# Sharing one-hot construction between the Scalar and Vector engines, computing layer 1 in transposed form, and interleaving the MLP tail with the pair products

A Trainium2 kernel in raw Bass, reviewed for correctness before it was run.

## The reference

~~~python
import numpy as np
import jax
import jax.numpy as jnp
def _softmax(x, axis=-1):
    return jax.nn.softmax(x, axis=axis)
def _gelu(x):
    return jax.nn.gelu(x, approximate=True)
def _silu(x):
    return jax.nn.silu(x)
def _sigmoid(x):
    return jax.nn.sigmoid(x)
def _layernorm(x, axis=-1, eps=1e-05):
    m = jnp.mean(x, axis=axis, keepdims=True)
    v = jnp.var(x, axis=axis, keepdims=True)
    return (x - m) / jnp.sqrt(v + eps)
def _scatter_add(tgt, idx, src, axis=0):
    return tgt.at[idx].add(src)
def _segment_sum(src, seg, n):
    return jax.ops.segment_sum(src, seg, n)
kernel_name = 'mk_dlrm_tower_d1_rec_r8_20a897'
def setup_inputs(seed: int=0):
    np.random.seed(seed)
    _w = jnp.asarray
    def _rec_inputs():
        import jax
        import jax.numpy as jnp
        _tk = jax.random.key(seed)
        ids = jnp.stack([jax.random.randint(jax.random.fold_in(_tk, 200 + f), (512,), 0, v, jnp.int32) for f, v in enumerate([12500, 1250, 125000, 12500, 1250, 1000, 12500, 1250, 1250, 12500, 12500, 1000, 1000, 1000, 1250, 12500, 1250, 12500, 12500, 1250, 1000, 1250, 1250, 1250, 1000, 1000])], axis=1)
        tbl_0 = 0.05 * jax.random.normal(jax.random.fold_in(_tk, 500 + 0), (12500, 128), jnp.float32)
        tbl_1 = 0.05 * jax.random.normal(jax.random.fold_in(_tk, 500 + 1), (1250, 128), jnp.float32)
        tbl_2 = 0.05 * jax.random.normal(jax.random.fold_in(_tk, 500 + 2), (125000, 128), jnp.float32)
        tbl_3 = 0.05 * jax.random.normal(jax.random.fold_in(_tk, 500 + 3), (12500, 128), jnp.float32)
        tbl_4 = 0.05 * jax.random.normal(jax.random.fold_in(_tk, 500 + 4), (1250, 128), jnp.float32)
        tbl_5 = 0.05 * jax.random.normal(jax.random.fold_in(_tk, 500 + 5), (1000, 128), jnp.float32)
        tbl_6 = 0.05 * jax.random.normal(jax.random.fold_in(_tk, 500 + 6), (12500, 128), jnp.float32)
        tbl_7 = 0.05 * jax.random.normal(jax.random.fold_in(_tk, 500 + 7), (1250, 128), jnp.float32)
        tbl_8 = 0.05 * jax.random.normal(jax.random.fold_in(_tk, 500 + 8), (1250, 128), jnp.float32)
        tbl_9 = 0.05 * jax.random.normal(jax.random.fold_in(_tk, 500 + 9), (12500, 128), jnp.float32)
        tbl_10 = 0.05 * jax.random.normal(jax.random.fold_in(_tk, 500 + 10), (12500, 128), jnp.float32)
        tbl_11 = 0.05 * jax.random.normal(jax.random.fold_in(_tk, 500 + 11), (1000, 128), jnp.float32)
        tbl_12 = 0.05 * jax.random.normal(jax.random.fold_in(_tk, 500 + 12), (1000, 128), jnp.float32)
        tbl_13 = 0.05 * jax.random.normal(jax.random.fold_in(_tk, 500 + 13), (1000, 128), jnp.float32)
        tbl_14 = 0.05 * jax.random.normal(jax.random.fold_in(_tk, 500 + 14), (1250, 128), jnp.float32)
        tbl_15 = 0.05 * jax.random.normal(jax.random.fold_in(_tk, 500 + 15), (12500, 128), jnp.float32)
        tbl_16 = 0.05 * jax.random.normal(jax.random.fold_in(_tk, 500 + 16), (1250, 128), jnp.float32)
        tbl_17 = 0.05 * jax.random.normal(jax.random.fold_in(_tk, 500 + 17), (12500, 128), jnp.float32)
        tbl_18 = 0.05 * jax.random.normal(jax.random.fold_in(_tk, 500 + 18), (12500, 128), jnp.float32)
        tbl_19 = 0.05 * jax.random.normal(jax.random.fold_in(_tk, 500 + 19), (1250, 128), jnp.float32)
        tbl_20 = 0.05 * jax.random.normal(jax.random.fold_in(_tk, 500 + 20), (1000, 128), jnp.float32)
        tbl_21 = 0.05 * jax.random.normal(jax.random.fold_in(_tk, 500 + 21), (1250, 128), jnp.float32)
        tbl_22 = 0.05 * jax.random.normal(jax.random.fold_in(_tk, 500 + 22), (1250, 128), jnp.float32)
        tbl_23 = 0.05 * jax.random.normal(jax.random.fold_in(_tk, 500 + 23), (1250, 128), jnp.float32)
        tbl_24 = 0.05 * jax.random.normal(jax.random.fold_in(_tk, 500 + 24), (1000, 128), jnp.float32)
        tbl_25 = 0.05 * jax.random.normal(jax.random.fold_in(_tk, 500 + 25), (1000, 128), jnp.float32)
        _rk = jax.random.fold_in(_tk, 7)
        r_dense_features = -0.000520686 + 1.00062 * jax.random.normal(jax.random.fold_in(_rk, 101), (512, 128), jnp.float32)
        W_top1 = 0.0405887 * jax.random.normal(jax.random.fold_in(_tk, 801), (607, 512), jnp.float32)
        W_top2 = 0.0441942 * jax.random.normal(jax.random.fold_in(_tk, 802), (512, 256), jnp.float32)
        W_top3 = 0.0625 * jax.random.normal(jax.random.fold_in(_tk, 803), (256, 1), jnp.float32)
        b_top1 = jnp.zeros((512,), jnp.float32)
        b_top2 = jnp.zeros((256,), jnp.float32)
        return (r_dense_features, ids, tbl_0, tbl_1, tbl_2, tbl_3, tbl_4, tbl_5, tbl_6, tbl_7, tbl_8, tbl_9, tbl_10, tbl_11, tbl_12, tbl_13, tbl_14, tbl_15, tbl_16, tbl_17, tbl_18, tbl_19, tbl_20, tbl_21, tbl_22, tbl_23, tbl_24, tbl_25, W_top1, b_top1, W_top2, b_top2, W_top3)
    r_dense_features, ids, tbl_0, tbl_1, tbl_2, tbl_3, tbl_4, tbl_5, tbl_6, tbl_7, tbl_8, tbl_9, tbl_10, tbl_11, tbl_12, tbl_13, tbl_14, tbl_15, tbl_16, tbl_17, tbl_18, tbl_19, tbl_20, tbl_21, tbl_22, tbl_23, tbl_24, tbl_25, W_top1, b_top1, W_top2, b_top2, W_top3 = _rec_inputs()
    def _L0_rec_setup():
        import jax, jax.numpy as jnp
        import numpy as np
        B, F, D = (2048, 26, 128)
        key = jax.random.key(seed)
        k1, k2 = jax.random.split(key)
        dense_features = jax.random.normal(k1, (B, D), dtype=jnp.float32)
        sparse_values = jax.random.normal(k2, (B, F, D), dtype=jnp.float32)
        return {'dense_features': dense_features, 'sparse_values': sparse_values}
    _L0_rec_all = _L0_rec_setup()
    _L0_rec_in = {k: v for k, v in _L0_rec_all.items() if k in ()}
    del _L0_rec_all
    return {'r_dense_features': r_dense_features, 'ids': ids, 'tbl_0': tbl_0, 'tbl_1': tbl_1, 'tbl_2': tbl_2, 'tbl_3': tbl_3, 'tbl_4': tbl_4, 'tbl_5': tbl_5, 'tbl_6': tbl_6, 'tbl_7': tbl_7, 'tbl_8': tbl_8, 'tbl_9': tbl_9, 'tbl_10': tbl_10, 'tbl_11': tbl_11, 'tbl_12': tbl_12, 'tbl_13': tbl_13, 'tbl_14': tbl_14, 'tbl_15': tbl_15, 'tbl_16': tbl_16, 'tbl_17': tbl_17, 'tbl_18': tbl_18, 'tbl_19': tbl_19, 'tbl_20': tbl_20, 'tbl_21': tbl_21, 'tbl_22': tbl_22, 'tbl_23': tbl_23, 'tbl_24': tbl_24, 'tbl_25': tbl_25, 'W_top1': W_top1, 'b_top1': b_top1, 'W_top2': W_top2, 'b_top2': b_top2, 'W_top3': W_top3}
def reference(r_dense_features, ids, tbl_0, tbl_1, tbl_2, tbl_3, tbl_4, tbl_5, tbl_6, tbl_7, tbl_8, tbl_9, tbl_10, tbl_11, tbl_12, tbl_13, tbl_14, tbl_15, tbl_16, tbl_17, tbl_18, tbl_19, tbl_20, tbl_21, tbl_22, tbl_23, tbl_24, tbl_25, W_top1, b_top1, W_top2, b_top2, W_top3):
    import jax
    import jax.numpy as jnp
    def _L0_rec_ref(dense_features, sparse_values):
        import jax, jax.numpy as jnp
        import numpy as np
        B, F, D = (2048, 26, 128)
        sd = jnp.einsum('bfd,bd->bf', sparse_values, dense_features)
        ss = jnp.einsum('bfd,bgd->bfg', sparse_values, sparse_values)
        iu, ju = jnp.triu_indices(F, k=1)
        pairs = ss[:, iu, ju]
        return jnp.concatenate([dense_features, sd, pairs], axis=1)
    e = jnp.stack([tbl_0[ids[:, 0]], tbl_1[ids[:, 1]], tbl_2[ids[:, 2]], tbl_3[ids[:, 3]], tbl_4[ids[:, 4]], tbl_5[ids[:, 5]], tbl_6[ids[:, 6]], tbl_7[ids[:, 7]], tbl_8[ids[:, 8]], tbl_9[ids[:, 9]], tbl_10[ids[:, 10]], tbl_11[ids[:, 11]], tbl_12[ids[:, 12]], tbl_13[ids[:, 13]], tbl_14[ids[:, 14]], tbl_15[ids[:, 15]], tbl_16[ids[:, 16]], tbl_17[ids[:, 17]], tbl_18[ids[:, 18]], tbl_19[ids[:, 19]], tbl_20[ids[:, 20]], tbl_21[ids[:, 21]], tbl_22[ids[:, 22]], tbl_23[ids[:, 23]], tbl_24[ids[:, 24]], tbl_25[ids[:, 25]]], axis=1)
    z = _L0_rec_ref(r_dense_features, e)
    z = z.reshape(z.shape[0], -1)
    h = jnp.concatenate([z, r_dense_features], axis=1)
    h = jnp.maximum(h @ W_top1 + b_top1, 0.0)
    h = jnp.maximum(h @ W_top2 + b_top2, 0.0)
    y = h @ W_top3
    return y
_drawn_inputs = setup_inputs
def setup_inputs(seed=0):
    import zlib
    import numpy as np
    out = dict(_drawn_inputs(seed))
    spreads = {'b_top1': (0.0, 0.1), 'b_top2': (0.0, 0.1)}
    factors = {}
    for name, (base, spread) in spreads.items():
        noise = np.random.default_rng([zlib.crc32(name.encode()), seed]).standard_normal(out[name].shape)
        drawn = base * np.exp(spread * noise) if base else spread * noise
        out[name] = jnp.asarray(drawn.astype(out[name].dtype))
    for name, factor in factors.items():
        out[name] = (out[name] * factor).astype(out[name].dtype)
    return out
~~~

## The kernel before

This version passed the check below.

~~~python
import concourse.bass as bass
from concourse import mybir
from contextlib import ExitStack
P = 128
F = 26
NF = F + 1
SLOT = 32
T = 4
SH = NF // 2
ROWS = NF + SH
ZF = 9
ZT = NF // ZF
ZP = ZF * SH
QB = 4
TABLE_ROWS = [12500, 1250, 125000, 12500, 1250, 1000, 12500, 1250, 1250, 12500, 12500, 1000, 1000, 1000,
              1250, 12500, 1250, 12500, 12500, 1250, 1000, 1250, 1250, 1250, 1000, 1000]
PICKED = sorted(range(F), key=lambda f: TABLE_ROWS[f])[:9]
GATHERED = [f for f in range(F) if f not in PICKED]
NP, NGA = len(PICKED), len(GATHERED)
SLOTS = GATHERED + [F] + PICKED
OP = 125
CH = [TABLE_ROWS[f] // OP for f in PICKED]
MAXCH = max(CH)
RING = 8
NG = -(-(NGA + 1) // QB)
H1, H2 = 512, 256
def dlrm_kernel(nc, x, ids, ids_picked, tables, w_pairs, w_dense, b1, w2, b2, w3, out):
    fp32, fp32r, i32 = mybir.dt.float32, mybir.dt.float32r, mybir.dt.int32
    ALU, ACT = mybir.AluOpType, mybir.ActivationFunctionType
    with ExitStack() as ctx:
        def sb(name, shape, dt=fp32):
            return ctx.enter_context(nc.sbuf_tensor(name, shape, dt))
        def ps(name, shape):
            return ctx.enter_context(nc.psum_tensor(name, shape, fp32))
        def sem(name):
            return ctx.enter_context(nc.semaphore(name))
        idx = sb("idx", [P, T, F], i32)
        rows = sb("rows", [P, 2, NGA, P])
        idp = sb("idp", [OP, 2, T, P], i32)
        key = sb("key", [OP, len(set(CH)), MAXCH])
        keyi = sb("keyi", [OP, len(set(CH)), MAXCH], i32)
        raw = sb("raw", [OP, 2, MAXCH, P])
        hi = sb("hi", [OP, 2, MAXCH, P], fp32r)
        lo = sb("lo", [OP, 2, MAXCH, P], fp32r)
        hot = sb("hot", [OP, RING, T * P], fp32r)
        dense = sb("dense", [P, T, P])
        ET = sb("ET", [P, T, SLOT, P // SLOT, SLOT])
        xT = sb("xT", [P, T, P])
        S = sb("S", [P, 2, NF, SLOT])
        G = sb("G", [P, ROWS, SLOT])
        z = sb("z", [P, 2, NF, SH])
        zT = sb("zT", [P, 2, ZT, P])
        h1 = sb("h1", [P, H1])
        h1T = sb("h1T", [P, H1 // P, P])
        h2 = sb("h2", [P, H2])
        h2w = sb("h2w", [P, H2])
        y = sb("y", [P, T])
        wp = sb("wp", [P, ZT, H1])
        wd = sb("wd", [P, 2, H1])
        wds = sb("wds", [P, H1])
        w2s = sb("w2s", [P, H1 // P, H2])
        b2s = sb("b2s", [P, H2])
        w3s = sb("w3s", [P, H2])
        zero = sb("zero", [P, P])
        ident = sb("ident", [P, P])
        TP = [ps(f"TP{i}", [P, QB, P]) for i in range(2)]
        GP = [ps(f"GP{i}", [P, 2, 512]) for i in range(2)]
        PL = ps("PL", [P, H1])
        PM = ps("PM", [P, 512])
        s_ids, s_x, s_wp, s_wd, s_w2, s_bw = (sem(n) for n in ("s_ids", "s_x", "s_wp", "s_wd", "s_w2", "s_bw"))
        s_gath = [[sem(f"s_gath{t}_{n}") for n in range(NG)] for t in range(T)]
        s_zero = sem("s_zero")
        s_ident = sem("s_ident")
        s_fill = sem("s_fill")
        s_wds = sem("s_wds")
        s_tp = sem("s_tp")
        s_et = [sem("s_et0"), sem("s_et1")]
        s_key = sem("s_key")
        s_raw = [[sem(f"s_raw{b}"), sem(f"s_idp{b}")] for b in range(2)]
        s_hi = sem("s_hi")
        s_lo = sem("s_lo")
        s_hot = sem("s_hot")
        s_used = sem("s_used")
        s_pc = sem("s_pc")
        s_gram = sem("s_gram")
        s_sa = sem("s_sa")
        s_sv = sem("s_sv")
        s_g = sem("s_g")
        s_zp = sem("s_zp")
        s_z = sem("s_z")
        s_zc = sem("s_zc")
        s_l1 = sem("s_l1")
        s_h1 = sem("s_h1")
        s_ht = sem("s_ht")
        s_htc = sem("s_htc")
        s_l2 = sem("s_l2")
        s_h2 = sem("s_h2")
        s_y = sem("s_y")
        s_out = sem("s_out")
        block = ctx.enter_context(nc.Block())
        PB = [PL, PM]
        def slots(n):
            return range(QB * n, min(QB * n + QB, NGA + 1))
        def used(j):
            return sum(CH[:j])
        def owner(i):
            return 0 if i < NP - 1 else i % 2
        def copied(e, i):
            return len([k for k in range(i + 1) if owner(k) == e])
        def circular():
            return bass.AP(G[:, :, :].tensor, G[:, :, :].offset + SLOT,
                           [list(G[:, :, :].ap[0]), [SLOT + 1, NF], [SLOT, SH]])
        @block.sync
        def _(sp):
            sp.dma_start(idx[:, :, :], ids.rearrange("(p t) f -> p t f", t=T)).then_inc(s_ids, 16)
            def load_picked(j):
                if j >= 2:
                    sp.wait_ge(s_lo, j - 1)
                    sp.wait_ge(s_used, used(j - 1))
                sp.dma_start(idp[:, j % 2, :, :].rearrange("k t p -> k (t p)"),
                             ids_picked[j:j + 1, :, :].rearrange("a t p -> a (t p)").to_broadcast([OP, T * P])
                             ).then_inc(s_raw[j % 2][1], 16)
                sp.dma_start(raw[:, j % 2, 0:CH[j], :],
                             tables[PICKED[j]].rearrange("(p c) d -> p c d", p=OP)).then_inc(s_raw[j % 2][0], 16)
            load_picked(0)
            load_picked(1)
            sp.dma_start(dense[:, :, :], x.rearrange("(p t) d -> p t d", t=T)).then_inc(s_x, 16)
            sp.dma_start(wd[:, :, :], w_dense.rearrange("a k n -> k a n")).then_inc(s_wd, 16)
            sp.dma_start(wp[0:ZP, :, :], w_pairs.rearrange("i k n -> k i n")).then_inc(s_wp, 16)
            sp.dma_start(wp[ZP:ZP + 1, ZT - 1, :], b1.rearrange("(a n) -> a n", a=1)).then_inc(s_wp, 16)
            sp.dma_start(w2s[:, :, :], w2.rearrange("(c k) n -> k c n", k=P)).then_inc(s_w2, 16)
            sp.dma_start(b2s[:, :], b2.rearrange("(a n) -> a n", a=1).to_broadcast([P, H2])).then_inc(s_bw, 16)
            sp.dma_start(w3s[:, :], w3.rearrange("n a -> a n").to_broadcast([P, H2])).then_inc(s_bw, 16)
            for j in range(2, NP):
                load_picked(j)
            sp.wait_ge(s_y, T)
            sp.dma_start(out.rearrange("(p t) a -> p (t a)", t=T), y[:, :]).then_inc(s_out, 16)
            sp.wait_ge(s_out, 16)
        @block.gpsimd
        def _(pool):
            nc.gpsimd.memset(zero[:, :], 0.0).then_inc(s_zero, 1)
            pool.wait_ge(s_zero, 1)
            nc.gpsimd.affine_select(out=ident[:, :], in_=zero[:, :], compare_op=ALU.not_equal, fill=1.0,
                                    base=0, pattern=[[-1, P]], channel_multiplier=1).then_inc(s_ident, 1)
            for k, ch in enumerate(sorted(set(CH))):
                nc.gpsimd.iota(keyi[:, k, :], pattern=[[1, MAXCH]], base=0, channel_multiplier=ch).then_inc(s_key, 1)
            pool.wait_ge(s_ids, 16)
            for t in range(T):
                for k, f in enumerate(GATHERED):
                    if t >= 2 and k % QB == 0:
                        pool.wait_ge(s_tp, NG * (t - 2) + k // QB + 1)
                    pool.indirect_dma_start(
                        out=rows[:, t % 2, k, :], out_offset=None, in_=tables[f],
                        in_offset=bass.IndirectOffsetOnAxis(ap=idx[:, t, f:f + 1], axis=0),
                    ).then_inc(s_gath[t][k // QB], 16)
        def copy_features(eng, copy, i):
            t, n = i // NG, i % NG
            eng.wait_ge(s_tp, i + 1)
            fs = slots(n)
            if fs[-1] == NGA:
                copy(xT[:, t, :], TP[i % 2][:, len(fs) - 1, :])
            copy(ET[:, t, :, :, fs[0]:fs[-1] + 1].rearrange("d r q f -> d f q r"),
                 TP[i % 2][:, 0:len(fs), :].rearrange("d f (q r) -> d f q r", r=SLOT)).then_inc(s_et[owner(i)], 1)
        def copy_products(eng, copy, done, t, quadrants):
            if t >= 2:
                eng.wait_ge(s_g, 2 * (t - 1))
            for m in range(4):
                k = 4 * t + m
                eng.wait_ge(s_gram, k + 1)
                for j in quadrants:
                    q = slice(SLOT * j, SLOT * (j + 1))
                    src = GP[k % 2][q, :, 0:16 * NF].rearrange("p b (r c) -> p b r c", r=4)[:, :, :, NF * j:NF * (j + 1)]
                    dst = S[q, t % 2, :, 8 * m:8 * m + 8].rearrange("p g (b r) -> p b r g", b=2)
                    last = copy(dst, src)
                last.then_inc(done, 1)
        @block.scalar
        def _(act):
            def copy(dst, src):
                return nc.scalar.activation(dst, src, ACT.Copy)
            def pairs(t):
                act.wait_ge(s_z, t + 1)
                if t == 0:
                    act.wait_ge(s_fill, 1)
                if t >= 2:
                    act.wait_ge(s_l1, t - 1)
                copy(zT[0:ZP, t % 2, :, :], PM[0:ZP, 0:ZT * P].rearrange("k (i p) -> k i p", i=ZT)).then_inc(s_zc, 1)
            def relu1(t):
                act.wait_ge(s_l1, t + 1)
                if t >= 1:
                    act.wait_ge(s_ht, t)
                nc.scalar.activation(h1[:, :], PL[:, :], ACT.Relu).then_inc(s_h1, 1)
            def split_hi(j):
                act.wait_ge(s_raw[j % 2][0], 16 * (j // 2 + 1))
                if j >= 2:
                    act.wait_ge(s_used, used(j - 1))
                copy(hi[:, j % 2, 0:CH[j], :], raw[:, j % 2, 0:CH[j], :]).then_inc(s_hi, 1)
            def picked(j):
                act.wait_ge(s_used, used(j + 1))
                copy(ET[:, :, :, :, NGA + 1 + j].rearrange("d t r q -> d t q r"),
                     PB[j % 2][:, :].rearrange("d (t q r) -> d t q r", t=T, r=SLOT)).then_inc(s_pc, 1)
            split_hi(0)
            for j in range(NP):
                if j + 1 < NP:
                    split_hi(j + 1)
                if j >= 1:
                    copy_features(act, copy, j - 1)
                picked(j)
            for t in range(T + 1):
                for n in range(NG):
                    i = NG * t + n
                    if t < T and i >= NP - 1 and owner(i) == 0:
                        copy_features(act, copy, i)
                    if t >= 1 and n == 1:
                        pairs(t - 1)
                    if t >= 1 and n == 2:
                        relu1(t - 1)
                if t < T:
                    copy_products(act, copy, s_sa, t, (0, 1))
        @block.vector
        def _(dve):
            def copy(dst, src):
                return nc.vector.tensor_copy(dst, src)
            def swap(t):
                dve.wait_ge(s_sa, 4 * (t + 1))
                dve.wait_ge(s_sv, 4 * (t + 1))
                if t >= 1:
                    dve.wait_ge(s_zp, t)
                nc.vector.transpose(G[:, 0:NF, :], S[:, t % 2, :, :]).then_inc(s_g, 1)
                nc.vector.transpose(G[:, NF:ROWS, :], S[:, t % 2, 0:SH, :]).then_inc(s_g, 1)
                dve.wait_ge(s_g, 2 * (t + 1))
                if t >= 2:
                    dve.wait_ge(s_z, t - 1)
                copy(z[:, t % 2, :, :], circular()).then_inc(s_zp, 1)
            def hidden(t):
                dve.wait_ge(s_ht, t + 1)
                if t >= 1:
                    dve.wait_ge(s_l2, t)
                copy(h1T[:, :, :], PM[:, :].rearrange("k (c p) -> k c p", c=H1 // P)).then_inc(s_htc, 1)
            def score(t):
                dve.wait_ge(s_l2, t + 1)
                if t == 0:
                    dve.wait_ge(s_bw, 32)
                if t >= 1:
                    dve.wait_ge(s_y, t)
                nc.vector.tensor_tensor(h2[:, :], PM[:, 0:H2], b2s[:, :], ALU.add).then_inc(s_h2, 1)
                dve.wait_ge(s_h2, t + 1)
                nc.vector.scalar_tensor_tensor(out=h2w[:, :], in0=h2[:, :], scalar=0.0, in1=w3s[:, :],
                                               op0=ALU.max, op1=ALU.mult,
                                               accum_out=y[:, t:t + 1]).then_inc(s_y, 1)
            def split_lo(j):
                dve.wait_ge(s_hi, j + 1)
                if j >= 2:
                    dve.wait_ge(s_used, used(j - 1))
                nc.vector.tensor_tensor(lo[:, j % 2, 0:CH[j], :], raw[:, j % 2, 0:CH[j], :],
                                        hi[:, j % 2, 0:CH[j], :].bitcast(fp32), ALU.subtract).then_inc(s_lo, 1)
            def one_hot(j):
                dve.wait_ge(s_raw[j % 2][1], 16 * (j // 2 + 1))
                for c in range(CH[j]):
                    q = sum(CH[:j]) + c
                    if q >= RING:
                        dve.wait_ge(s_used, q - RING + 1)
                    nc.vector.tensor_scalar(hot[:, q % RING, :], idp[:, j % 2, :, :].rearrange("k t p -> k (t p)"),
                                            key[:, sorted(set(CH)).index(CH[j]), c:c + 1], None,
                                            ALU.is_equal).then_inc(s_hot, 1)
            nc.vector.memset(zT[:, :, :, :], 1.0).then_inc(s_fill, 1)
            nc.vector.memset(ET[:, :, :, :, NF:SLOT], 0.0).then_inc(s_fill, 1)
            dve.wait_ge(s_key, len(set(CH)))
            copy(key[:, :, :], keyi[:, :, :]).then_inc(s_key, 1)
            dve.wait_ge(s_key, len(set(CH)) + 1)
            for j in range(NP):
                split_lo(j)
                one_hot(j)
            dve.wait_ge(s_wd, 16)
            nc.vector.tensor_tensor(wds[:, :], wd[:, 0, :], wd[:, 1, :], ALU.add).then_inc(s_wds, 1)
            for t in range(T + 1):
                for n in range(NG):
                    i = NG * t + n
                    if t < T and i >= NP - 1 and owner(i) == 1:
                        copy_features(dve, copy, i)
                    if t >= 1 and n == 3:
                        hidden(t - 1)
                    if t >= 1 and n == 4:
                        score(t - 1)
                if t < T:
                    copy_products(dve, copy, s_sv, t, (2, 3))
                    swap(t)
        @block.tensor
        def _(pe):
            def look_up(j):
                if j >= 2:
                    pe.wait_ge(s_pc, j - 1)
                pe.wait_ge(s_lo, j + 1)
                for c in range(CH[j]):
                    q = sum(CH[:j]) + c
                    pe.wait_ge(s_hot, q + 1)
                    nc.tensor.matmul(PB[j % 2][:, :], hi[:, j % 2, c, :], hot[:, q % RING, :],
                                     start=c == 0, stop=False)
                    last = nc.tensor.matmul(PB[j % 2][:, :], lo[:, j % 2, c, :], hot[:, q % RING, :],
                                            start=False, stop=c == CH[j] - 1)
                    last.then_inc(s_used, 1)
            def transposes(i):
                t, n = i // NG, i % NG
                fs = slots(n)
                pe.wait_ge(s_gath[t][n], 16 * len([f for f in fs if f < NGA]))
                if i >= 2:
                    e = owner(i - 2)
                    pe.wait_ge(s_et[e], copied(e, i - 2))
                for k, f in enumerate(fs):
                    src = rows[:, t % 2, f, :] if f < NGA else dense[:, t, :]
                    last = nc.tensor.transpose(TP[i % 2][:, k, :], src, ident[:, :])
                last.then_inc(s_tp, 1)
            def products(t):
                for e in range(2):
                    if copied(e, NG * (t + 1) - 1):
                        pe.wait_ge(s_et[e], copied(e, NG * (t + 1) - 1))
                if t == 0:
                    pe.wait_ge(s_pc, NP)
                    pe.wait_ge(s_fill, 2)
                for m in range(4):
                    k = 4 * t + m
                    if k >= 2:
                        pe.wait_ge(s_sa, k - 1)
                        pe.wait_ge(s_sv, k - 1)
                    for r in range(8 * m, 8 * m + 8):
                        four = ET[:, t, r, :, :]
                        c = 4 * NF * (r % 4)
                        last = nc.tensor.matmul(GP[k % 2][:, (r // 4) % 2, c:c + 4 * NF], four, four[:, :, 0:NF],
                                                start=True, stop=True)
                    last.then_inc(s_gram, 1)
            def pair_transposes(t):
                pe.wait_ge(s_zp, t + 1)
                if t >= 1:
                    pe.wait_ge(s_h2, t)
                for i in range(ZT):
                    last = nc.tensor.transpose(PM[0:ZP, P * i:P * (i + 1)], z[:, t % 2, ZF * i:ZF * (i + 1), :], ident[:, :])
                last.then_inc(s_z, 1)
            def layer1(t):
                if t == 0:
                    pe.wait_ge(s_wds, 1)
                    pe.wait_ge(s_wp, 32)
                if t >= 1:
                    pe.wait_ge(s_h1, t)
                nc.tensor.matmul(PL[:, :], xT[:, t, :], wds[:, :], start=True, stop=False)
                pe.wait_ge(s_zc, t + 1)
                for i in range(ZT):
                    k = ZP + (i == ZT - 1)
                    last = nc.tensor.matmul(PL[:, :], zT[0:k, t % 2, i, :], wp[0:k, i, :],
                                            start=False, stop=i == ZT - 1)
                last.then_inc(s_l1, 1)
            def hidden_transposes(t):
                pe.wait_ge(s_h1, t + 1)
                for c in range(H1 // P):
                    last = nc.tensor.transpose(PM[:, P * c:P * (c + 1)], h1[:, P * c:P * (c + 1)], ident[:, :])
                last.then_inc(s_ht, 1)
            def layer2(t):
                if t == 0:
                    pe.wait_ge(s_w2, 16)
                pe.wait_ge(s_htc, t + 1)
                for c in range(H1 // P):
                    last = nc.tensor.matmul(PM[:, 0:H2], h1T[:, c, :], w2s[:, c, :],
                                            start=c == 0, stop=c == H1 // P - 1)
                last.then_inc(s_l2, 1)
            pe.wait_ge(s_ident, 1)
            pe.wait_ge(s_x, 16)
            for j in range(NP):
                look_up(j)
                if j >= 1:
                    transposes(j - 1)
            for t in range(T + 1):
                for n in range(NG):
                    i = NG * t + n
                    if t < T and i >= NP - 1:
                        transposes(i)
                    if t >= 1 and n == 1:
                        pair_transposes(t - 1)
                    if t >= 1 and n == 2:
                        layer1(t - 1)
                    if t >= 1 and n == 3:
                        hidden_transposes(t - 1)
                    if t >= 1 and n == 4:
                        layer2(t - 1)
                if t < T:
                    products(t)
def pair_rows():
    order = []
    for i in range(NF):
        for s in range(1, SH + 1):
            a, b = sorted((SLOTS[i], SLOTS[(i + s) % NF]))
            if b == F:
                order.append(P + a)
            else:
                order.append(P + F + a * F - a * (a + 1) // 2 + b - a - 1)
    return order
def kernel(**inputs):
    import numpy as np
    import concourse.bacc as bacc
    from concourse import mybir as mb
    from concourse.bass_utils import run_bass_kernel_spmd
    w1 = np.asarray(inputs["W_top1"])
    arrays = {name: np.ascontiguousarray(a) for name, a in inputs.items() if name != "W_top1"}
    arrays["w_pairs"] = np.ascontiguousarray(w1[pair_rows()].reshape(ZT, ZP, H1))
    arrays["w_dense"] = np.ascontiguousarray(np.stack([w1[0:P], w1[-P:]]))
    arrays["ids_picked"] = np.ascontiguousarray(arrays["ids"].reshape(P, T, F)[:, :, PICKED].transpose(2, 1, 0))
    nc = bacc.Bacc("TRN2", target_bir_lowering=False, num_devices=1)
    ap = {name: nc.dram_tensor("in_" + name, a.shape, mb.dt.from_np(a.dtype), kind="ExternalInput").ap()
          for name, a in arrays.items()}
    batch = arrays["ids"].shape[0]
    out = nc.dram_tensor("out_0", (batch, 1), mb.dt.float32, kind="ExternalOutput").ap()
    dlrm_kernel(nc, ap["r_dense_features"], ap["ids"], ap["ids_picked"], [ap[f"tbl_{f}"] for f in range(F)],
                ap["w_pairs"], ap["w_dense"], ap["b_top1"], ap["W_top2"], ap["b_top2"], ap["W_top3"], out)
    r = run_bass_kernel_spmd(nc, [{"in_" + name: a for name, a in arrays.items()}], core_ids=[0])
    return r.results[0]["out_0"]
~~~

## The change

The change takes work off the Vector engine and shortens the tensor engine's critical path. The Scalar engine now builds the first one-hot block of each picked table as relu(1 - |key - id|). It also zero-fills the unused ET slots and issues the first id load. Lookups run all the high-part matmuls before the low-part ones, so they can start before the low split is ready. Layer 1 swaps its operands and produces the hidden activations already transposed, which removes four transposes and a copy per batch tile, and the MLP steps of tile t-1 are placed between the four product groups of tile t.

~~~diff
--- before.py
+++ after.py
@@ -13,16 +13,18 @@
 ZP = ZF * SH
 QB = 4
 TABLE_ROWS = [12500, 1250, 125000, 12500, 1250, 1000, 12500, 1250, 1250, 12500, 12500, 1000, 1000, 1000,
               1250, 12500, 1250, 12500, 12500, 1250, 1000, 1250, 1250, 1250, 1000, 1000]
-PICKED = sorted(range(F), key=lambda f: TABLE_ROWS[f])[:9]
+NP = 9
+PICKED = sorted(range(F), key=lambda f: TABLE_ROWS[f])[:NP]
 GATHERED = [f for f in range(F) if f not in PICKED]
-NP, NGA = len(PICKED), len(GATHERED)
+NGA = len(GATHERED)
 SLOTS = GATHERED + [F] + PICKED
 OP = 125
 CH = [TABLE_ROWS[f] // OP for f in PICKED]
 MAXCH = max(CH)
-RING = 8
+ACT_BLOCKS = 1
+RING = 12
 NG = -(-(NGA + 1) // QB)
 H1, H2 = 512, 256
 def dlrm_kernel(nc, x, ids, ids_picked, tables, w_pairs, w_dense, b1, w2, b2, w3, out):
     fp32, fp32r, i32 = mybir.dt.float32, mybir.dt.float32r, mybir.dt.int32
@@ -41,17 +43,17 @@
         keyi = sb("keyi", [OP, len(set(CH)), MAXCH], i32)
         raw = sb("raw", [OP, 2, MAXCH, P])
         hi = sb("hi", [OP, 2, MAXCH, P], fp32r)
         lo = sb("lo", [OP, 2, MAXCH, P], fp32r)
+        dist = sb("dist", [OP, T * P])
         hot = sb("hot", [OP, RING, T * P], fp32r)
         dense = sb("dense", [P, T, P])
         ET = sb("ET", [P, T, SLOT, P // SLOT, SLOT])
         xT = sb("xT", [P, T, P])
         S = sb("S", [P, 2, NF, SLOT])
         G = sb("G", [P, ROWS, SLOT])
         z = sb("z", [P, 2, NF, SH])
         zT = sb("zT", [P, 2, ZT, P])
-        h1 = sb("h1", [P, H1])
         h1T = sb("h1T", [P, H1 // P, P])
         h2 = sb("h2", [P, H2])
         h2w = sb("h2w", [P, H2])
         y = sb("y", [P, T])
@@ -78,9 +80,10 @@
         s_key = sem("s_key")
         s_raw = [[sem(f"s_raw{b}"), sem(f"s_idp{b}")] for b in range(2)]
         s_hi = sem("s_hi")
         s_lo = sem("s_lo")
-        s_hot = sem("s_hot")
+        s_hot = [sem("s_hot0"), sem("s_hot1")]
+        s_dist = sem("s_dist")
         s_used = sem("s_used")
         s_pc = sem("s_pc")
         s_gram = sem("s_gram")
         s_sa = sem("s_sa")
@@ -90,10 +93,8 @@
         s_z = sem("s_z")
         s_zc = sem("s_zc")
         s_l1 = sem("s_l1")
         s_h1 = sem("s_h1")
-        s_ht = sem("s_ht")
-        s_htc = sem("s_htc")
         s_l2 = sem("s_l2")
         s_h2 = sem("s_h2")
         s_y = sem("s_y")
         s_out = sem("s_out")
@@ -102,27 +103,38 @@
         def slots(n):
             return range(QB * n, min(QB * n + QB, NGA + 1))
         def used(j):
             return sum(CH[:j])
+        def builder(c):
+            return 0 if c < ACT_BLOCKS else 1
+        def built(e, j, c):
+            return sum(len([b for b in range(CH[i]) if builder(b) == e and (i < j or b <= c)]) for i in range(j + 1))
         def owner(i):
-            return 0 if i < NP - 1 else i % 2
+            return 0 if i < NP - 1 else 1 - i % 2
         def copied(e, i):
             return len([k for k in range(i + 1) if owner(k) == e])
+        def kind(j):
+            return sorted(set(CH)).index(CH[j])
+        def banks(t):
+            return range(max(NG * t, NP - 1), NG * (t + 1)) if t < T else ()
         def circular():
             return bass.AP(G[:, :, :].tensor, G[:, :, :].offset + SLOT,
                            [list(G[:, :, :].ap[0]), [SLOT + 1, NF], [SLOT, SH]])
+        def load_ids(queue, j):
+            queue.dma_start(idp[:, j % 2, :, :].rearrange("k t p -> k (t p)"),
+                            ids_picked[j:j + 1, :, :].rearrange("a t p -> a (t p)").to_broadcast([OP, T * P])
+                            ).then_inc(s_raw[j % 2][1], 16)
         @block.sync
         def _(sp):
             sp.dma_start(idx[:, :, :], ids.rearrange("(p t) f -> p t f", t=T)).then_inc(s_ids, 16)
             def load_picked(j):
                 if j >= 2:
                     sp.wait_ge(s_lo, j - 1)
                     sp.wait_ge(s_used, used(j - 1))
-                sp.dma_start(idp[:, j % 2, :, :].rearrange("k t p -> k (t p)"),
-                             ids_picked[j:j + 1, :, :].rearrange("a t p -> a (t p)").to_broadcast([OP, T * P])
-                             ).then_inc(s_raw[j % 2][1], 16)
                 sp.dma_start(raw[:, j % 2, 0:CH[j], :],
                              tables[PICKED[j]].rearrange("(p c) d -> p c d", p=OP)).then_inc(s_raw[j % 2][0], 16)
+                if j >= 1:
+                    load_ids(sp, j)
             load_picked(0)
             load_picked(1)
             sp.dma_start(dense[:, :, :], x.rearrange("(p t) d -> p t d", t=T)).then_inc(s_x, 16)
             sp.dma_start(wd[:, :, :], w_dense.rearrange("a k n -> k a n")).then_inc(s_wd, 16)
@@ -160,20 +172,19 @@
             if fs[-1] == NGA:
                 copy(xT[:, t, :], TP[i % 2][:, len(fs) - 1, :])
             copy(ET[:, t, :, :, fs[0]:fs[-1] + 1].rearrange("d r q f -> d f q r"),
                  TP[i % 2][:, 0:len(fs), :].rearrange("d f (q r) -> d f q r", r=SLOT)).then_inc(s_et[owner(i)], 1)
-        def copy_products(eng, copy, done, t, quadrants):
-            if t >= 2:
+        def copy_products(eng, copy, done, t, m, quadrants):
+            if t >= 2 and m == 0:
                 eng.wait_ge(s_g, 2 * (t - 1))
-            for m in range(4):
-                k = 4 * t + m
-                eng.wait_ge(s_gram, k + 1)
-                for j in quadrants:
-                    q = slice(SLOT * j, SLOT * (j + 1))
-                    src = GP[k % 2][q, :, 0:16 * NF].rearrange("p b (r c) -> p b r c", r=4)[:, :, :, NF * j:NF * (j + 1)]
-                    dst = S[q, t % 2, :, 8 * m:8 * m + 8].rearrange("p g (b r) -> p b r g", b=2)
-                    last = copy(dst, src)
-                last.then_inc(done, 1)
+            k = 4 * t + m
+            eng.wait_ge(s_gram, k + 1)
+            for j in quadrants:
+                q = slice(SLOT * j, SLOT * (j + 1))
+                src = GP[k % 2][q, :, 0:16 * NF].rearrange("p b (r c) -> p b r c", r=4)[:, :, :, NF * j:NF * (j + 1)]
+                dst = S[q, t % 2, :, 8 * m:8 * m + 8].rearrange("p g (b r) -> p b r g", b=2)
+                last = copy(dst, src)
+            last.then_inc(done, 1)
         @block.scalar
         def _(act):
             def copy(dst, src):
                 return nc.scalar.activation(dst, src, ACT.Copy)
@@ -186,10 +197,10 @@
                 copy(zT[0:ZP, t % 2, :, :], PM[0:ZP, 0:ZT * P].rearrange("k (i p) -> k i p", i=ZT)).then_inc(s_zc, 1)
             def relu1(t):
                 act.wait_ge(s_l1, t + 1)
                 if t >= 1:
-                    act.wait_ge(s_ht, t)
-                nc.scalar.activation(h1[:, :], PL[:, :], ACT.Relu).then_inc(s_h1, 1)
+                    act.wait_ge(s_l2, t)
+                nc.scalar.activation(h1T[:, :, :].rearrange("k c p -> k (c p)"), PL[:, :], ACT.Relu).then_inc(s_h1, 1)
             def split_hi(j):
                 act.wait_ge(s_raw[j % 2][0], 16 * (j // 2 + 1))
                 if j >= 2:
                     act.wait_ge(s_used, used(j - 1))
@@ -197,26 +208,48 @@
             def picked(j):
                 act.wait_ge(s_used, used(j + 1))
                 copy(ET[:, :, :, :, NGA + 1 + j].rearrange("d t r q -> d t q r"),
                      PB[j % 2][:, :].rearrange("d (t q r) -> d t q r", t=T, r=SLOT)).then_inc(s_pc, 1)
+            def one_hot(j):
+                act.wait_ge(s_raw[j % 2][1], 16 * (j // 2 + 1))
+                if j == 0:
+                    act.wait_ge(s_key, len(set(CH)) + 1)
+                for c in range(CH[j]):
+                    q = used(j) + c
+                    if builder(c) != 0:
+                        continue
+                    b = built(0, j, c)
+                    if b > 1:
+                        act.wait_ge(s_hot[0], b - 1)
+                    nc.scalar.activation(dist[:, :], idp[:, j % 2, :, :].rearrange("k t p -> k (t p)"), ACT.Abs,
+                                         bias=key[:, kind(j), c:c + 1], scale=-1.0).then_inc(s_dist, 1)
+                    act.wait_ge(s_dist, b)
+                    if q >= RING:
+                        act.wait_ge(s_used, q - RING + 1)
+                    nc.scalar.activation(hot[:, q % RING, :], dist[:, :], ACT.Relu,
+                                         bias=1.0, scale=-1.0).then_inc(s_hot[0], 1)
+            load_ids(act, 0)
+            nc.scalar.memzero(ET[:, :, :, :, NF:SLOT]).then_inc(s_fill, 1)
+            one_hot(0)
             split_hi(0)
             for j in range(NP):
                 if j + 1 < NP:
                     split_hi(j + 1)
+                    one_hot(j + 1)
                 if j >= 1:
                     copy_features(act, copy, j - 1)
                 picked(j)
             for t in range(T + 1):
-                for n in range(NG):
-                    i = NG * t + n
-                    if t < T and i >= NP - 1 and owner(i) == 0:
+                for i in banks(t):
+                    if owner(i) == 0:
                         copy_features(act, copy, i)
-                    if t >= 1 and n == 1:
+                for m in range(4):
+                    if t < T:
+                        copy_products(act, copy, s_sa, t, m, (0, 1))
+                    if t >= 1 and m == 0:
                         pairs(t - 1)
-                    if t >= 1 and n == 2:
+                    if t >= 1 and m == 1:
                         relu1(t - 1)
-                if t < T:
-                    copy_products(act, copy, s_sa, t, (0, 1))
         @block.vector
         def _(dve):
             def copy(dst, src):
                 return nc.vector.tensor_copy(dst, src)
@@ -230,13 +263,8 @@
                 dve.wait_ge(s_g, 2 * (t + 1))
                 if t >= 2:
                     dve.wait_ge(s_z, t - 1)
                 copy(z[:, t % 2, :, :], circular()).then_inc(s_zp, 1)
-            def hidden(t):
-                dve.wait_ge(s_ht, t + 1)
-                if t >= 1:
-                    dve.wait_ge(s_l2, t)
-                copy(h1T[:, :, :], PM[:, :].rearrange("k (c p) -> k c p", c=H1 // P)).then_inc(s_htc, 1)
             def score(t):
                 dve.wait_ge(s_l2, t + 1)
                 if t == 0:
                     dve.wait_ge(s_bw, 32)
@@ -255,50 +283,51 @@
                                         hi[:, j % 2, 0:CH[j], :].bitcast(fp32), ALU.subtract).then_inc(s_lo, 1)
             def one_hot(j):
                 dve.wait_ge(s_raw[j % 2][1], 16 * (j // 2 + 1))
                 for c in range(CH[j]):
-                    q = sum(CH[:j]) + c
+                    q = used(j) + c
+                    if builder(c) != 1:
+                        continue
                     if q >= RING:
                         dve.wait_ge(s_used, q - RING + 1)
                     nc.vector.tensor_scalar(hot[:, q % RING, :], idp[:, j % 2, :, :].rearrange("k t p -> k (t p)"),
-                                            key[:, sorted(set(CH)).index(CH[j]), c:c + 1], None,
-                                            ALU.is_equal).then_inc(s_hot, 1)
+                                            key[:, kind(j), c:c + 1], None, ALU.is_equal).then_inc(s_hot[1], 1)
             nc.vector.memset(zT[:, :, :, :], 1.0).then_inc(s_fill, 1)
-            nc.vector.memset(ET[:, :, :, :, NF:SLOT], 0.0).then_inc(s_fill, 1)
             dve.wait_ge(s_key, len(set(CH)))
             copy(key[:, :, :], keyi[:, :, :]).then_inc(s_key, 1)
             dve.wait_ge(s_key, len(set(CH)) + 1)
             for j in range(NP):
+                one_hot(j)
                 split_lo(j)
-                one_hot(j)
             dve.wait_ge(s_wd, 16)
             nc.vector.tensor_tensor(wds[:, :], wd[:, 0, :], wd[:, 1, :], ALU.add).then_inc(s_wds, 1)
             for t in range(T + 1):
-                for n in range(NG):
-                    i = NG * t + n
-                    if t < T and i >= NP - 1 and owner(i) == 1:
+                for i in banks(t):
+                    if owner(i) == 1:
                         copy_features(dve, copy, i)
-                    if t >= 1 and n == 3:
-                        hidden(t - 1)
-                    if t >= 1 and n == 4:
+                for m in range(4):
+                    if t < T:
+                        copy_products(dve, copy, s_sv, t, m, (2, 3))
+                    if t >= 1 and m == 3:
                         score(t - 1)
                 if t < T:
-                    copy_products(dve, copy, s_sv, t, (2, 3))
                     swap(t)
         @block.tensor
         def _(pe):
             def look_up(j):
                 if j >= 2:
                     pe.wait_ge(s_pc, j - 1)
-                pe.wait_ge(s_lo, j + 1)
                 for c in range(CH[j]):
-                    q = sum(CH[:j]) + c
-                    pe.wait_ge(s_hot, q + 1)
-                    nc.tensor.matmul(PB[j % 2][:, :], hi[:, j % 2, c, :], hot[:, q % RING, :],
+                    if c == 0:
+                        pe.wait_ge(s_hi, j + 1)
+                    pe.wait_ge(s_hot[builder(c)], built(builder(c), j, c))
+                    nc.tensor.matmul(PB[j % 2][:, :], hi[:, j % 2, c, :], hot[:, (used(j) + c) % RING, :],
                                      start=c == 0, stop=False)
-                    last = nc.tensor.matmul(PB[j % 2][:, :], lo[:, j % 2, c, :], hot[:, q % RING, :],
-                                            start=False, stop=c == CH[j] - 1)
-                    last.then_inc(s_used, 1)
+                for c in range(CH[j]):
+                    if c == 0:
+                        pe.wait_ge(s_lo, j + 1)
+                    nc.tensor.matmul(PB[j % 2][:, :], lo[:, j % 2, c, :], hot[:, (used(j) + c) % RING, :],
+                                     start=False, stop=c == CH[j] - 1).then_inc(s_used, 1)
             def transposes(i):
                 t, n = i // NG, i % NG
                 fs = slots(n)
                 pe.wait_ge(s_gath[t][n], 16 * len([f for f in fs if f < NGA]))
@@ -308,26 +337,26 @@
                 for k, f in enumerate(fs):
                     src = rows[:, t % 2, f, :] if f < NGA else dense[:, t, :]
                     last = nc.tensor.transpose(TP[i % 2][:, k, :], src, ident[:, :])
                 last.then_inc(s_tp, 1)
-            def products(t):
-                for e in range(2):
-                    if copied(e, NG * (t + 1) - 1):
-                        pe.wait_ge(s_et[e], copied(e, NG * (t + 1) - 1))
-                if t == 0:
-                    pe.wait_ge(s_pc, NP)
-                    pe.wait_ge(s_fill, 2)
-                for m in range(4):
-                    k = 4 * t + m
-                    if k >= 2:
-                        pe.wait_ge(s_sa, k - 1)
-                        pe.wait_ge(s_sv, k - 1)
-                    for r in range(8 * m, 8 * m + 8):
-                        four = ET[:, t, r, :, :]
-                        c = 4 * NF * (r % 4)
-                        last = nc.tensor.matmul(GP[k % 2][:, (r // 4) % 2, c:c + 4 * NF], four, four[:, :, 0:NF],
-                                                start=True, stop=True)
-                    last.then_inc(s_gram, 1)
+            def products(t, m):
+                if m == 0:
+                    for e in range(2):
+                        if copied(e, NG * (t + 1) - 1):
+                            pe.wait_ge(s_et[e], copied(e, NG * (t + 1) - 1))
+                    if t == 0:
+                        pe.wait_ge(s_pc, NP)
+                        pe.wait_ge(s_fill, 2)
+                k = 4 * t + m
+                if k >= 2:
+                    pe.wait_ge(s_sa, k - 1)
+                    pe.wait_ge(s_sv, k - 1)
+                for r in range(8 * m, 8 * m + 8):
+                    four = ET[:, t, r, :, :]
+                    c = 4 * NF * (r % 4)
+                    last = nc.tensor.matmul(GP[k % 2][:, (r // 4) % 2, c:c + 4 * NF], four, four[:, :, 0:NF],
+                                            start=True, stop=True)
+                last.then_inc(s_gram, 1)
             def pair_transposes(t):
                 pe.wait_ge(s_zp, t + 1)
                 if t >= 1:
                     pe.wait_ge(s_h2, t)
@@ -339,24 +368,20 @@
                     pe.wait_ge(s_wds, 1)
                     pe.wait_ge(s_wp, 32)
                 if t >= 1:
                     pe.wait_ge(s_h1, t)
-                nc.tensor.matmul(PL[:, :], xT[:, t, :], wds[:, :], start=True, stop=False)
                 pe.wait_ge(s_zc, t + 1)
-                for i in range(ZT):
-                    k = ZP + (i == ZT - 1)
-                    last = nc.tensor.matmul(PL[:, :], zT[0:k, t % 2, i, :], wp[0:k, i, :],
-                                            start=False, stop=i == ZT - 1)
+                for n in range(0, H1, P):
+                    nc.tensor.matmul(PL[:, n:n + P], wds[:, n:n + P], xT[:, t, :], start=True, stop=False)
+                    for i in range(ZT):
+                        k = ZP + (i == ZT - 1)
+                        last = nc.tensor.matmul(PL[:, n:n + P], wp[0:k, i, n:n + P], zT[0:k, t % 2, i, :],
+                                                start=False, stop=i == ZT - 1)
                 last.then_inc(s_l1, 1)
-            def hidden_transposes(t):
-                pe.wait_ge(s_h1, t + 1)
-                for c in range(H1 // P):
-                    last = nc.tensor.transpose(PM[:, P * c:P * (c + 1)], h1[:, P * c:P * (c + 1)], ident[:, :])
-                last.then_inc(s_ht, 1)
             def layer2(t):
                 if t == 0:
                     pe.wait_ge(s_w2, 16)
-                pe.wait_ge(s_htc, t + 1)
+                pe.wait_ge(s_h1, t + 1)
                 for c in range(H1 // P):
                     last = nc.tensor.matmul(PM[:, 0:H2], h1T[:, c, :], w2s[:, c, :],
                                             start=c == 0, stop=c == H1 // P - 1)
                 last.then_inc(s_l2, 1)
@@ -366,22 +391,19 @@
                 look_up(j)
                 if j >= 1:
                     transposes(j - 1)
             for t in range(T + 1):
-                for n in range(NG):
-                    i = NG * t + n
-                    if t < T and i >= NP - 1:
-                        transposes(i)
-                    if t >= 1 and n == 1:
+                for i in banks(t):
+                    transposes(i)
+                for m in range(4):
+                    if t < T:
+                        products(t, m)
+                    if t >= 1 and m == 0:
                         pair_transposes(t - 1)
-                    if t >= 1 and n == 2:
+                    if t >= 1 and m == 1:
                         layer1(t - 1)
-                    if t >= 1 and n == 3:
-                        hidden_transposes(t - 1)
-                    if t >= 1 and n == 4:
+                    if t >= 1 and m == 2:
                         layer2(t - 1)
-                if t < T:
-                    products(t)
 def pair_rows():
     order = []
     for i in range(NF):
         for s in range(1, SH + 1):
~~~

## The check

The check is the build for the chip, then a run in the instruction-level simulator with its race detector on. The run must end, and the outputs must be finite and agree with the reference within bounds. The ways it can end:

A. it passes
B. a data race: two accesses to the same memory (SBUF, PSUM or DRAM) that nothing orders, a PSUM bank conflict among them
C. a semaphore race: a wait that different increments can meet, or an increment or clear that is not ordered with a wait and can change what the wait sees
D. deadlock or hang: instructions wait on each other for ever, whether the build finds the cycle, the simulator stops, or the run times out
E. NaN or inf turns up in an output or on the way
F. wrong values: finite, but they differ from the reference by more than the check allows
G. a read of memory that was never written or still holds another tile's data, or an access out of bounds
H. the build refuses the kernel: no space, an operand or instruction that the hardware rules do not allow, or a check of the builder such as low-precision accumulation
I. the chip stops the program with an error

## The review, before the run

Constants: CH = [8]*7 + [10]*2, NG = 5, NGA = 17, NP = 9, RING = 12.

**One-hot ring.** `s_used` now rises only in the low-part loop, so all CH[j] blocks of a table must be built before any is released. The last block of table j waits for used(j)+CH[j]-12. That is at most used(j)-2, so only earlier tables are needed. The worst case is j = 8: q = 75 needs `s_used` ≥ 64, while table 7 ends at 66. No cycle follows. Slots change engine (q = 4 on DVE, q = 16 on ACT), but each reuse waits for `q - RING + 1`, after both matmuls of the old block.

**Counts.** `s_hot` is one semaphore per engine. `built(0,j,0)` = j+1 and `built(1,0,7)` = 7, which match the increments. `dist` is guarded by `act.wait_ge(s_dist, b)` for the read and `act.wait_ge(s_hot[0], b - 1)` for reuse. ACT waits for `s_key` ≥ 3 before reading `key`.

**idp.** The first load is on the ACT queue and the rest on sync. The j = 2 load waits for `s_used` ≥ 8. PE reaches that only after the ACT and DVE blocks of table 0, and both engines had already passed their 16-wait. Neither the data nor `s_raw[0][1]` is ambiguous.

**hi, lo, raw.** PE waits for `s_hi`, then `s_lo`. Each overwrite still waits for used(j-1), and `raw` also waits for `s_lo`. DVE's order of one_hot before split_lo is safe, because one_hot(j) needs only split_lo(j-1).

**PL and layer 1.** `matmul(PL[:, n:n + P], wds[:, n:n + P], xT[:, t, :])` yields hidden rows by batch columns, which is h1T chunk n/128. K is 128 there; for the matmuls on `wp` and `zT` it is 117, or 118 with the bias row. The four accumulation groups share a bank but run one after another. By the Trainium skill's PSUM page, a new start clears bits and not data, so finished columns survive. Rewriting PL waits for `s_h1`.

**PM.** Pair transposes → ACT pairs → layer2 → score. PE passes `s_zc` ≥ t+1 in layer1 before layer2 writes PM. The next pair transposes wait for `s_h2`. h1T reuse waits for `s_l2` ≥ t.

**Interleaving.** For tile t, PE runs P0, pair, P1, layer1, P2, layer2, P3. ACT runs C0, pairs, C1, relu, C2, C3. DVE runs C0 to C3, score, swap. P2 needs C0, P3 needs C1, and relu needs layer1, which comes after P1. Each wait points backwards. The t = 4 trip drains the last tile.

**Feature owners.** Banks 8–19 now alternate with even on DVE. `copied`, `s_et` and the copy loops all use `owner`. For tile 1 the waits are 9 and 1. The dense slot travels with its bank.

**Space.** SBUF is about 186 KiB per partition. PSUM uses eight banks.

**Numerics.** Ids and keys are integers below 1250, so the distance is exact and relu gives exactly 0 or 1. `hot` is written as fp32r.

**Least trusted place: `s_fill`.** It used to rise twice from DVE in order. Now DVE's zT memset and ACT's `memzero` each add one, unordered. `act.wait_ge(s_fill, 1)` in `pairs(0)` can therefore be met by ACT's own increment and no longer proves zT was filled.

Another chain covers it. PE waits for `s_fill` ≥ 2 in `products(0, 0)` and then runs `pair_transposes(0)`. ACT waits for that `s_z` before it reaches the `s_fill` wait. Both increments precede the wait on every schedule, so zT is ordered and the value is already 2. Only a detector that ignores this path would object.

**Remaining doubt.** `nc.scalar.memzero`, an int32 input to Abs, and the immediate `bias=1.0` are new builder calls that no line here proves legal.

Chances: A 61%, B 4%, C 17%, D 2%, E 3%, F 3%, G 2%, H 7%, I 1%.

Forecast: A

## The result

The version passed the check.

## Why

The pass is direct evidence for the whole: the build accepted the kernel, the run ended, the race detector raised nothing and the values agreed. The reasons below come from reading the code; no run with a part removed is shown.

**Ring depth.** The change makes `look_up` run every high-part matmul of a table before the first low-part one, and only the low-part ones carry `.then_inc(s_used, 1)`. All CH[j] blocks of a table must therefore be built while none of them is released.
- CH is 8 for seven tables and 10 for two. The last block of table 8 is q = 75, and `dve.wait_ge(s_used, q - RING + 1)` asks for 64. Tables 0 to 7 give 66.
- With the old RING = 8, table 7 would have hung (not run). PE would stand in the high-part loop at c = 8, waiting for that block, with its low-part loop later in code order. The Vector engine would stand at q = 64, waiting for `s_used` 57. Only 56 increments exist before that low-part loop. By the same count ten slots are the least that avoids this hang (not run); the code has twelve.

**`s_fill`.** The two increments now come from two engines with no order between them, so `act.wait_ge(s_fill, 1)` alone no longer shows that zT was filled.
- PE passes `pe.wait_ge(s_fill, 2)` in `products(0, 0)`, and only later issues `pair_transposes(0)`.
- In `pairs(0)`, `act.wait_ge(s_z, t + 1)` stands before the `s_fill` wait. The semaphore already holds 2 when the Scalar engine reaches it.
- The `s_fill` wait on its own would not keep the copy into `zT[0:ZP, ...]` behind the memset that writes 1.0 there.

**One-hot built by the Scalar engine.** `act.wait_ge(s_dist, b)` orders Abs before Relu, and `act.wait_ge(s_hot[0], b - 1)` protects `dist` on reuse. PE waits on one semaphore per builder, with `built(0, j, 0)` = j + 1. A single shared count would not have told PE which engine's block had landed. The values are integers below 1250, so relu(1 − |key − id|) is exactly 0 or 1.

**idp.** The first load moves to the Scalar queue. The next user of that half is table 2's load, which waits for `s_used` ≥ used(1) = 8. By then both builders have finished table 0, so increments from the two queues never mix at a wait.

**Layer 1 in one bank.** Four accumulation groups share PL, each with its own `start=True`. They run one after another, `for n` outside and `for i` inside. The Trainium skill's PSUM page says that a start clears the written-bits of the bank but not its data, so finished columns survive. With the loops exchanged, a later group's start would clear the bits of an open group, and the open group's next matmul would overwrite that group's partial sum (not run).

**PM and h1T.** `layer1` waits for `s_zc` before `layer2` overwrites PM, and `pair_transposes` waits for `s_h2`. `relu1(t)` waits for `s_l2` ≥ t before it rewrites h1T.

The pass does not show whether the detector follows the `s_fill` chain itself or does not examine that wait so closely.

## On a chip

A simulator pass leaves open how closely the fp32r hi/lo split and the fp32r matmuls reproduce fp32 lookups on silicon; this rests on nothing shown. The PSUM bit-clearing that layer 1 relies on is stated by the PSUM page as measured on trn2.

## The review in hindsight

The forecast was right. The deciding step was at `s_fill`: the review saw that "`act.wait_ge(s_fill, 1)` in `pairs(0)` can therefore be met by ACT's own increment". It did not stop there and followed PE's wait for 2, then `s_z`, to show that both increments precede the wait.

The ring count was also done with the real table sizes and included the two tables of ten blocks, where too short a ring would have hung.

Besides the detector's view of `s_fill`, one point stayed open by reading. The legality of `nc.scalar.memzero`, the int32 input to Abs and the immediate `bias=1.0` was left as a doubt, because no line in view settles it. The build settled it.

## What to carry to other kernels

When a release is moved from the middle of a loop to a second loop after it, recount the ring: it must hold everything that is built before the first release, for the largest trip. When one of two increments of a shared semaphore moves to another engine, recheck every wait below the full count and look for another chain that orders it. When several accumulation groups share a PSUM bank, check that each finishes before the next one starts.
